# A change to a kernel

A Trainium2 kernel in Tile for eight cores. Each change is traced through the code before it is run; then its result is given, and at the end why.

## The inputs

From the reference program:

~~~python
kernel_name = 'mk_cond_resid_d1_seqx_r2_e96b3f'
_drawn_inputs = setup_float32
def setup_float32(seed: int=0):
    np.random.seed(seed)
    _w = jnp.asarray
    def _rec_inputs():
        import jax
        import jax.numpy as jnp
        _rk = jax.random.key(0)
        x = -0.0003929 + 0.9999 * jax.random.normal(jax.random.fold_in(_rk, 1), (128, 128, 512), jnp.float32)
        _lenS = 128 - jax.random.randint(jax.random.fold_in(_rk, 7), (128,), 0, max(1, 128 // 4) + 1, jnp.int32)
        _lenS2 = 128 - jax.random.randint(jax.random.fold_in(_rk, 8), (128,), 0, max(1, 128 // 4) + 1, jnp.int32)
        cond_2048 = 0.00782532 + 1.00527 * jax.random.normal(jax.random.fold_in(_rk, 11), (128, 1024), jnp.float32)
        return (x, cond_2048)
    x, cond_2048 = _rec_inputs()
    def _L0_cond_setup():
        import jax, jax.numpy as jnp
        import numpy as np
        B, S, D_MODEL, D_INNER, D_STATE = (4, 2048, 512, 1024, 16)
        key = jax.random.key(0)
        ks = jax.random.split(key, 12)
        inp = {'x': jax.random.normal(ks[0], (B, S, D_MODEL), jnp.float32), 't_emb': jax.random.normal(ks[1], (B, D_INNER), jnp.float32), 'W_in': jax.random.normal(ks[2], (2 * D_INNER, D_MODEL), jnp.float32) * 0.02, 'W_conv': jax.random.normal(ks[3], (D_INNER, 1, 4), jnp.float32) * 0.1, 'b_conv': jnp.zeros((D_INNER,), jnp.float32), 'ln_g': jnp.ones((D_INNER,), jnp.float32), 'ln_b': jnp.zeros((D_INNER,), jnp.float32), 'W_xproj': jax.random.normal(ks[4], (3 * D_STATE, D_INNER), jnp.float32) * 0.02, 'W_dt': jax.random.normal(ks[5], (D_STATE, D_STATE), jnp.float32) * 0.01, 'b_dt': jax.random.uniform(ks[6], (D_STATE,), jnp.float32) * 0.1, 'A_log': jax.random.normal(ks[7], (D_STATE,), jnp.float32) * 0.1, 'D': jnp.ones((D_INNER,), jnp.float32) * 0.1, 'W_out': jax.random.normal(ks[8], (D_MODEL, D_INNER), jnp.float32) * 0.02}
        return inp
    _L0_cond_all = _L0_cond_setup()
    _L0_cond_in = {k: v for k, v in _L0_cond_all.items() if k in ('W_in', 'W_conv', 'b_conv', 'ln_g', 'ln_b', 'W_xproj', 'W_dt', 'b_dt', 'A_log', 'D', 'W_out')}
    del _L0_cond_all
    return {'x': x, 'cond_2048': cond_2048, 'L0_cond_W_in': _L0_cond_in['W_in'], 'L0_cond_W_conv': _L0_cond_in['W_conv'], 'L0_cond_b_conv': _L0_cond_in['b_conv'], 'L0_cond_ln_g': _L0_cond_in['ln_g'], 'L0_cond_ln_b': _L0_cond_in['ln_b'], 'L0_cond_W_xproj': _L0_cond_in['W_xproj'], 'L0_cond_W_dt': _L0_cond_in['W_dt'], 'L0_cond_b_dt': _L0_cond_in['b_dt'], 'L0_cond_A_log': _L0_cond_in['A_log'], 'L0_cond_D': _L0_cond_in['D'], 'L0_cond_W_out': _L0_cond_in['W_out']}
def setup_float32(seed=0):
    import zlib
    import numpy as np
    out = dict(_drawn_inputs(seed))
    spreads = {'L0_cond_b_conv': (0.0, 0.1),
     'L0_cond_ln_g': (1.0, 0.2),
     'L0_cond_ln_b': (0.0, 0.1),
     'L0_cond_D': (0.10000000149011612, 0.6)}
    factors = {'L0_cond_W_dt': 34.564, 'L0_cond_b_dt': 27.367, 'L0_cond_A_log': 8.0}
    for name, (base, spread) in spreads.items():
        noise = np.random.default_rng([zlib.crc32(name.encode()), seed]).standard_normal(out[name].shape)
        drawn = base * np.exp(spread * noise) if base else spread * noise
        out[name] = jnp.asarray(drawn.astype(out[name].dtype))
    for name, factor in factors.items():
        out[name] = (out[name] * factor).astype(out[name].dtype)
    return out
def setup_inputs():
    return {k: jnp.asarray(v).astype(jnp.bfloat16) for k, v in setup_float32(0).items()}
~~~

## The kernel

This version passes the check below.

~~~python
from contextlib import ExitStack
import ml_dtypes
import numpy as np
import concourse.bass as bass
from concourse import mybir
from concourse.dve_ops import TENSOR_ADD_SAT
F32 = mybir.dt.float32
F16 = mybir.dt.float16
BF16 = mybir.dt.bfloat16
ACT = mybir.ActivationFunctionType
ALU = mybir.AluOpType
NB = 16
S = 128
DM = 512
DI = 1024
TB = 16
NK = S // TB
PREFIX = "L0_cond_"
def input_shard_spec():
    eight = ("core_a", "core_b", "hbm")
    return {"x": (eight, None, None), "cond_2048": (eight, None)}
def _constants():
    p = np.arange(128)
    j, tq, b = p // 32, (p // 8) % 4, p % 8
    t = tq * 4 + j
    dp = np.zeros((128, 4, 128), np.float16)
    for s in range(4):
        dp[(p + 32 * s) % 128, s, p] = 1
    pi = np.zeros((128, 128), np.float32)
    pi[p, t * 8 + b] = 1
    m48 = np.zeros((128, 48), np.float32)
    m48[:32, :32] = np.eye(32)
    rep = np.zeros((128, 128), np.float32)
    rep[p[:16], :] = (np.arange(128)[None, :] % 16 == np.arange(16)[:, None])
    ind = np.zeros((128, 2, 16, 8), np.float32)
    for r in range(16):
        ind[r, r // 8, :, r % 8] = 1
    first = [("idb", np.eye(128)), ("piT", pi.T)]
    part = [("ind", ind.reshape(128, 256))]
    half = [
        ("dp", dp.reshape(128, 512)),
        ("mtok", b[:, None] == np.arange(8)),
        ("rt", t[:, None] == np.arange(16)),
        ("mbd", (p // 16)[:, None] == np.arange(8)),
        ("mt4", tq[:, None] == np.arange(4)),
        ("m32", (p % 32)[:, None] == np.arange(32)),
    ]
    brain = [
        ("pi", pi),
        ("m48", m48),
        ("rep", rep),
    ]
    return first, half, brain, part
def kernel(tc, ins, outs):
    nc = tc.nc
    ctx = ExitStack()
    with ctx:
        _body(ctx, tc, nc, ins, outs)
def _body(ctx, tc, nc, ins, outs):
    x, cond = ins["x"], ins["cond_2048"]
    W = {k[len(PREFIX):]: v for k, v in ins.items() if k.startswith(PREFIX)}
    out = outs[0]
    cst = ctx.enter_context(tc.sbuf_pool(name="cst", bufs=1))
    wrk = ctx.enter_context(tc.sbuf_pool(name="wrk", bufs=2))
    hp = ctx.enter_context(tc.sbuf_pool(name="hp", bufs=16))
    pu = ctx.enter_context(tc.psum_pool(name="pu", bufs=3))
    pb = ctx.enter_context(tc.psum_pool(name="pb", bufs=2))
    C = {}
    parts3 = _constants()
    def load_const(i, nm, dt, npdt, eng):
        arr = np.concatenate([np.asarray(v, np.float32) for _, v in parts3[i]], axis=1).astype(npdt)
        t_ = cst.tile(list(arr.shape), dt, name="k_" + nm)
        eng.dma_start(out=t_[:], in_=nc.inline_tensor(arr, name="c_" + nm)[:])
        o = 0
        for n, v in parts3[i]:
            C[n] = t_[:, o:o + v.shape[1]]
            o += v.shape[1]
    early = [True]
    flip = [0]
    def bank(dtype=F32):
        n = 512 if dtype == F32 else 1024
        if early[0]:
            flip[0] += 1
            if flip[0] % 5 > 1:
                return pu.tile([128, 2 * n], dtype, name="u", tag="u")[:, 0:n]
        return pb.tile([128, n], dtype, name="bank", tag="bank")[:, :]
    WT = []
    def fetch_win(r):
        wt = hp.tile([128, 2, DM], BF16, name="wt", tag="h0", bufs=16)
        nc.sync.dma_start(out=wt[:], in_=W["W_in"][r * 128:(r + 2) * 128, :].rearrange("(a p) d -> p a d", p=128))
        WT.append((r, wt))
    ones = hp.tile([128, 128], F16, name="ones", tag="h1", bufs=16)
    nc.vector.memset(ones[:], 1.0)
    gb = cst.tile([128, DI], BF16, name="gb")
    nc.vector.memset(gb[:], 0.0)
    half = cst.tile([128, 2], F32, name="half")
    nc.vector.memset(half[:], 0.5)
    warm = cst.tile([128, 2], F32, name="warm")
    load_const(0, "ci", BF16, ml_dtypes.bfloat16, nc.sync)
    idb = C["idb"]
    wcr = hp.tile([8, 512], BF16, name="wcr", tag="h1", bufs=16)
    nc.scalar.dma_start(out=wcr[:], in_=W["W_conv"][:, :, :].rearrange("(o p) a q -> o (p a q)", p=128))
    load_const(1, "ch", F16, np.float16, nc.gpsimd)
    dp = C["dp"].rearrange("p (s n) -> p s n", s=4)
    fetch_win(0)
    xs = [wrk.tile([128, 2, DM], BF16, name="x", tag="x", bufs=4)]
    xq = x[:, :, :].rearrange("(g b) t d -> b t g d", g=2)
    for b, eng in enumerate((nc.scalar, nc.gpsimd, nc.sync, nc.scalar, nc.gpsimd, nc.sync, nc.scalar, nc.gpsimd)):
        eng.dma_start(out=xs[0][b::8, :, :], in_=xq[b, 0:TB])
    fetch_win(2)
    load_const(3, "cp", BF16, ml_dtypes.bfloat16, nc.gpsimd)
    cnd = cst.tile([16, DI], BF16, name="cnd")
    nc.gpsimd.dma_start(out=cnd[:], in_=cond[:, :])
    vrow = hp.tile([24, 128], BF16, name="vrow", tag="h1", bufs=16)
    for i, n in enumerate(("ln_g", "ln_b", "b_conv")):
        nc.scalar.dma_start(out=vrow[8 * i:8 * i + 8, :], in_=W[n][:].rearrange("(o p) -> o p", p=128))
    nc.scalar.activation(warm[:], half[:], ACT.Silu)
    fetch_win(4)
    fetch_win(6)
    load_const(2, "cb", BF16, ml_dtypes.bfloat16, nc.sync)
    wx = hp.tile([48, DI], BF16, name="wx", tag="h1", bufs=16)
    nc.sync.dma_start(out=wx[:], in_=W["W_xproj"][:, :])
    nc.sync.dma_start(out=C["m48"][32:48, 32:48], in_=W["W_dt"][:, :].rearrange("a b -> b a"), allow_slow_non_contiguous=True)
    small = cst.tile([16, 2], BF16, name="small")
    nc.sync.dma_start(out=small[:, 0:1], in_=W["b_dt"][:].unsqueeze(1), allow_slow_non_contiguous=True)
    nc.sync.dma_start(out=small[:, 1:2], in_=W["A_log"][:].unsqueeze(1), allow_slow_non_contiguous=True)
    nc.gpsimd.dma_start(out=gb[16:17, :], in_=W["ln_g"][:].unsqueeze(0))
    nc.gpsimd.dma_start(out=gb[17:18, :], in_=W["ln_b"][:].unsqueeze(0))
    winT = cst.tile([128, 4, 2 * DI], BF16, name="winT")
    woutT = cst.tile([128, 8, DM], BF16, name="woutT")
    dbc = cst.tile([128, DI], BF16, name="dbc")
    nc.gpsimd.dma_start(out=dbc[:], in_=W["D"][:].partition_broadcast(128))
    xdr = [nc.dram_tensor(f"xrel{k}", [2, 128, DM], BF16) for k in range(NK)]
    def relay_x(k):
        if k < NK:
            for g in range(2):
                nc.sync.dma_start(out=xdr[k][g].rearrange("(t b) d -> b t d", b=8), in_=x[g * 8:g * 8 + 8, k * TB:(k + 1) * TB, :])
    def load_x(k):
        t_ = wrk.tile([128, 2, DM], BF16, name="x", tag="x", bufs=4)
        nc.sync.dma_start(out=t_[:], in_=xdr[k][:, :, :].rearrange("g p d -> p g d"))
        xs.append(t_)
    relay_x(1)
    wp = cst.tile([128, 8, 49], F16, name="wp")
    nc.vector.memset(wp[:], 1.0)
    zero16 = cst.tile([128, 16], F32, name="zero16")
    nc.vector.memset(zero16[:], 0.0)
    minus1 = cst.tile([128, 2, 16], F32, name="minus1")
    nc.vector.memset(minus1[:], -1.0)
    xr = cst.tile([128, 8, 2, 19, 8], F16, name="xr")
    nc.gpsimd.memset(xr[:, :, :, 0:3, :].rearrange("p c g t b -> p (c g) (t b)"), 0.0)
    NW = 2
    WYs, MSs = [], []
    for i in range(NW):
        ms = cst.tile([128, 2, 128], F16, name=f"ms{i}")
        nc.gpsimd.memset(ms[:], 0.0)
        MSs.append(ms)
        wy = cst.tile([128, 2, 16, 32], F16, name=f"wy{i}")
        nc.gpsimd.memset(wy[:], 0.0)
        WYs.append(wy)
    hzero = hp.tile([128, DI], F16, name="h", tag="h1", bufs=16)
    nc.gpsimd.memset(hzero[:], 0.0)
    cvec = cst.tile([128, 56], F32, name="cvec")
    lng, lnb, bcv = cvec[:, 0:8], cvec[:, 8:16], cvec[:, 16:24]
    diagw = cst.tile([128, 8, 4, 128], F16, name="diagw")
    dg = cst.tile([128, 8, 128], F16, name="dg")
    mt4 = cst.tile([128, 4], F32, name="mt4")
    wraw = cst.tile([128, 8, 48], F16, name="wraw")
    srow = cst.tile([128, 2, 48], F32, name="srow")
    bda = cst.tile([128, 2], F32, name="bda")
    bB = hp.tile([128, 8, 128], F16, name="bB", tag="h1", bufs=16)
    def turn_win():
        r, wt = WT.pop(0)
        pt = bank(BF16)
        for a in range(2):
            for kd in range(4):
                nc.tensor.transpose(pt[:, (kd * 2 + a) * 128:(kd * 2 + a + 1) * 128], wt[:, a, kd * 128:(kd + 1) * 128], idb)
        if early[0] and r % 4:
            nc.vector.tensor_copy(out=winT[:, :, r * 128:(r + 2) * 128], in_=pt.rearrange("p (k c) -> p k c", k=4))
        else:
            nc.scalar.copy(out=winT[:, :, r * 128:(r + 2) * 128], in_=pt.rearrange("p (k c) -> p k c", k=4))
    def warm_up():
        ps = bank()
        for _ in range(9):
            nc.tensor.matmul(ps, lhsT=ones[:], rhs=ones[:].unsqueeze(1).to_broadcast([128, 4, 128]), start=True, stop=True)
    def taps():
        pt = bank(BF16)
        for q in range(4):
            nc.tensor.transpose(pt[:, 8 * q:8 * q + 8], wcr[:].rearrange("o (p q) -> o q p", q=4)[:, q, :], idb[0:8, 0:8])
        nc.vector.tensor_copy(out=cvec[:, 24:56], in_=pt[:, 0:32])
    def diagonals(c):
        for q in range(4):
            nc.vector.tensor_scalar(out=diagw[:, c, q, :], in0=dp[:, 0, :], scalar1=cvec[:, 24 + q * 8 + c:25 + q * 8 + c], scalar2=None, op0=ALU.mult)
    def vectors():
        pt = bank(BF16)
        nc.tensor.transpose(pt[:, 0:24], vrow[:], idb[0:24, 0:24])
        nc.vector.tensor_copy(out=cvec[:, 0:24], in_=pt[:, 0:24])
        nc.vector.tensor_copy(out=mt4[:], in_=C["mt4"])
        nc.gpsimd.tensor_copy(out=bB[:], in_=lnb.unsqueeze(2).to_broadcast([128, 8, 128]))
        for c in range(8):
            nc.gpsimd.tensor_tensor(out=dg[:, c, :], in0=dp[:, 0, :], in1=lng[:, c:c + 1].to_broadcast([128, 128]), op=ALU.mult)
    def project_weights():
        wps = bank()
        for c in range(8):
            nc.tensor.matmul(wps[:, c * 48:(c + 1) * 48], lhsT=wx[:, c * 128:(c + 1) * 128], rhs=C["m48"][0:48, :], start=True, stop=True)
        nc.vector.tensor_copy(out=wraw[:], in_=wps[:, 0:384].rearrange("p (c m) -> p c m", c=8))
        nc.vector.tensor_tensor(out=wp[:, :, 0:48], in0=wraw[:], in1=lng.unsqueeze(2).to_broadcast([128, 8, 48]), op=ALU.mult)
    def more_weights():
        srp = bank()
        for c in range(8):
            nc.tensor.matmul(srp[:, 0:48], lhsT=ones[:], rhs=wp[:, c, 0:48], start=(c == 0), stop=(c == 7))
        for c in range(8):
            nc.tensor.matmul(srp[:, 64:112], lhsT=bB[:, c, :], rhs=wraw[:, c, :], start=(c == 0), stop=(c == 7))
        nc.vector.tensor_copy(out=srow[:], in_=srp[:, 0:128].rearrange("p (a m) -> p a m", a=2)[:, :, 0:48])
        bap = bank()
        nc.tensor.matmul(bap[:, 0:2], lhsT=C["rep"][0:16, :], rhs=small[:], start=True, stop=True)
        nc.vector.tensor_copy(out=bda[:, 0:1], in_=bap[:, 0:1])
        nc.scalar.activation(bda[:, 1:2], bap[:, 1:2], ACT.Tanh)
        nc.vector.tensor_scalar(out=bda[:, 1:2], in0=bda[:, 1:2], scalar1=-0.01, scalar2=None, op0=ALU.mult)
    def piece(pe, act=0.0, pool=0.0, need=None, mark=None):
        return pe, act, pool, need, mark
    wts = []
    def fetch_late():
        for r in range(8, 16, 2):
            fetch_win(r)
        for r in range(4):
            wt = hp.tile([128, DI], BF16, name="wt", tag="h0", bufs=16)
            nc.sync.dma_start(out=wt[:], in_=W["W_out"][r * 128:(r + 1) * 128, :])
            wts.append(wt)
    def late_weights():
        for r in range(4):
            yield piece(0.55, 0.95, need=("w", r))
            turn_win()
        for r in range(4):
            yield piece(0.55, 0.95, need=("w", 4 + r))
            pt = bank(BF16)
            for c in range(8):
                nc.tensor.transpose(pt[:, c * 128:(c + 1) * 128], wts[r][:, c * 128:(c + 1) * 128], idb)
            nc.scalar.copy(out=woutT[:, :, r * 128:(r + 1) * 128], in_=pt.rearrange("p (c m) -> p c m", c=8))
    ST = {}
    def front(k):
        st = ST[k] = {}
        yield piece(0.55, 0.95, need=("x", k), mark=("xT", k))
        if k == 0:
            warm_up()
            turn_win()
            taps()
        pt = bank(BF16)
        for kd in range(4):
            for g in range(2):
                nc.tensor.transpose(pt[:, (kd * 2 + g) * 128:(kd * 2 + g + 1) * 128], xs[k][:, g, kd * 128:(kd + 1) * 128], C["piT"])
        xT = st["xT"] = wrk.tile([128, 4, 2, 128], BF16, name="xT", tag="xT", bufs=4)
        if k == 0:
            nc.vector.tensor_copy(out=xT[:].rearrange("p a b c -> p (a b c)"), in_=pt)
        else:
            nc.scalar.copy(out=xT[:].rearrange("p a b c -> p (a b c)"), in_=pt)
        if k == 0:
            diagonals(0)
            diagonals(1)
        xc = st["xc"] = wrk.tile([128, 8, 2, 224], F16, name="xc", tag="xc", bufs=2)
        def conv(cp):
            ps = bank()
            for a in range(2):
                c = cp * 2 + a
                for g in range(2):
                    for q in range(4):
                        nc.tensor.matmul(ps[:, a * 256 + g * 128:a * 256 + (g + 1) * 128], lhsT=diagw[:, c, q, :],
                                         rhs=xr[:, c, g, q:q + 16, :].rearrange("p (u j) b -> p j u b", j=4), start=(q == 0), stop=(q == 3))
            for a in range(2):
                c = cp * 2 + a
                nc.scalar.activation(xc[:, c, :, 96:224], ps[:, a * 256:(a + 1) * 256].rearrange("p (g n) -> p g n", g=2), ACT.Silu, bias=bcv[:, c:c + 1])
            if k == 0:
                for a in range(2):
                    c = cp * 2 + a
                    nc.gpsimd.tensor_copy(out=xc[:, c, :, 0:96], in_=xc[:, c, :, 128:224])
            elif cp == 3:
                nc.scalar.dma_start(out=xc[:, :, :, 0:96].rearrange("p c g n -> p (c g) n"), in_=xc[:, :, :, 128:224].rearrange("p c g n -> p (c g) n"))
        for cp in range(4):
            if k == 0:
                if cp < 3:
                    turn_win()
                if cp == 1:
                    vectors()
            yield piece(-0.58, need=("xT", k))
            ps = bank()
            for a in range(2):
                c = cp * 2 + a
                o = ps[:, a * 256:(a + 1) * 256]
                for kd in range(4):
                    for g in range(2):
                        nc.tensor.matmul(o[:, g * 128:(g + 1) * 128], lhsT=winT[:, kd, c * 128:(c + 1) * 128], rhs=xT[:, kd, g, :].rearrange("p (j u b) -> p u j b", u=4, j=4), start=(kd == 0 and g == 0 and a == 0), stop=(kd == 3), skip_group_check=True)
                if a == 0:
                    yield piece(0.84, 0.5, mark=("xr", k, cp))
            dst = xr[:, cp * 2:cp * 2 + 2, :, 3:19, :].rearrange("p c g t b -> p (c g) t b")
            src = ps.rearrange("p (e t b) -> p e t b", e=4, t=16)
            for a in range(2):
                c = cp * 2 + a
                nc.tensor.matmul(ps[:, a * 256:(a + 1) * 256], lhsT=cnd[:, c * 128:(c + 1) * 128], rhs=C["ind"][0:16, :], start=False, stop=True, skip_group_check=True)
            if early[0]:
                nc.vector.tensor_copy(out=dst, in_=src)
                if k == 0 and cp < 3:
                    diagonals(2 * cp + 2)
                    diagonals(2 * cp + 3)
            else:
                nc.scalar.copy(out=dst, in_=src)
            if cp:
                yield piece(1.1, 0.75, need=("xr", k, cp - 1))
                conv(cp - 1)
        yield piece(1.1, 0.75, need=("xr", k, 3), mark=("xc", k))
        if k == 0:
            project_weights()
            more_weights()
        conv(3)
        yield piece(1.4, 0.2, 0.45, need=("xc", k), mark=("pr", k))
        ps = bank()
        psv = ps.rearrange("p (g n) -> p g n", g=2)
        for g in range(2):
            for c in range(8):
                for j in range(4):
                    blk = xc[:, c, g, 96 + 32 * j:128 + 32 * j]
                    nc.tensor.matmul(psv[32 * j:32 * j + 32, g, 0:32], lhsT=blk, rhs=blk, start=(c == 0 and g == 0), stop=(c == 7), skip_group_check=True)
            for c in range(8):
                nc.tensor.matmul(psv[:, g, 32:81], lhsT=xc[:, c, g, 96:224], rhs=wp[:, c, :], start=False, stop=(c == 7), skip_group_check=True)
        pr = st["pr"] = wrk.tile([128, 2, 81], F32, name="pr", tag="pr", bufs=1)
        nc.scalar.copy(out=pr[:], in_=psv[:, :, 0:81])
        if k + 1 < NK:
            nc.gpsimd.tensor_copy(out=xr[:, :, :, 0:3, :].rearrange("p c g t b -> p (c g) (t b)"),
                                  in_=xr[:, :, :, 16:19, :].rearrange("p c g t b -> p (c g) (t b)"))
    def back(k):
        st = ST[k]
        xc, pr = st["xc"], st["pr"]
        yield piece(0, 0, 2.9, need=("pr", k), mark=("b0", k))
        fast = early[0]
        ve = nc.vector if fast else nc.gpsimd
        e2 = wrk.tile([128, 2], F32, name="e2", tag="e2")
        junk = wrk.tile([128, 2, 32], F32, name="jd", tag="jd", bufs=1)
        if fast:
            for g in range(2):
                nc.vector.tensor_tensor_reduce(out=junk[:, g, :], in0=pr[:, g, 0:32], in1=C["m32"], scale=1.0 / DI, scalar=0.0, op0=ALU.mult, op1=ALU.add, accum_out=e2[:, g:g + 1])
        else:
            nc.gpsimd.tensor_tensor(out=junk[:], in0=pr[:, :, 0:32], in1=C["m32"].unsqueeze(1).to_broadcast([128, 2, 32]), op=ALU.mult)
            for g in range(2):
                nc.scalar.activation(junk[:, g, :], junk[:, g, :], ACT.Copy, scale=1.0 / DI, accum_out=e2[:, g:g + 1])
        sv = wrk.tile([128, 4, 2], F32, name="sv", tag="sv")
        ms = MSs[k % NW]
        ve.tensor_scalar(out=sv[:, 0, :], in0=pr[:, :, 80], scalar1=-1.0 / DI, scalar2=1.0, op0=ALU.mult, op1=ALU.mult)
        ve.tensor_tensor(out=sv[:, 3, :], in0=sv[:, 0, :], in1=sv[:, 0, :], op=ALU.mult)
        ve.tensor_tensor(out=sv[:, 3, :], in0=e2[:], in1=sv[:, 3, :], op=ALU.subtract)
        ve.tensor_scalar(out=sv[:, 3, :], in0=sv[:, 3, :], scalar1=0.0, scalar2=1e-5, op0=ALU.max, op1=ALU.add)
        nc.gpsimd.tensor_tensor(out=sv[:, 1, :], in0=sv[:, 3, :], in1=half[:], op=ALU.pow)
        wide = [128, 2, 48]
        q = wrk.tile(wide, F32, name="q", tag="q")
        q2 = wrk.tile(wide, F32, name="q2", tag="q2")
        ve.tensor_tensor(out=q[:], in0=srow[:, 0, :].unsqueeze(1).to_broadcast(wide), in1=sv[:, 0, :].unsqueeze(2).to_broadcast(wide), op=ALU.mult)
        ve.tensor_tensor(out=q[:], in0=q[:], in1=pr[:, :, 32:80], op=ALU.add)
        yield piece(0, 0, 1.8, need=("b0", k), mark=("b1", k))
        if fast:
            nc.vector.reciprocal(out=sv[:, 2, :], in_=sv[:, 1, :])
        else:
            nc.gpsimd.tensor_tensor(out=sv[:, 2, :], in0=sv[:, 1, :], in1=minus1[:, 0, 0:2], op=ALU.pow)
        ve.tensor_copy(out=ms[:, :, 16:19], in_=sv[:, 0:3, :].rearrange("p a g -> p g a"))
        ve.tensor_tensor(out=q2[:], in0=srow[:, 1, :].unsqueeze(1).to_broadcast(wide), in1=sv[:, 1, :].unsqueeze(2).to_broadcast(wide), op=ALU.mult)
        ve.tensor_tensor(out=q[:], in0=q[:], in1=q2[:], op=ALU.add)
        ve.tensor_tensor(out=q[:], in0=q[:], in1=sv[:, 2, :].unsqueeze(2).to_broadcast(wide), op=ALU.mult)
        yield piece(0.5, 0.6, need=("b1", k), mark=("b2", k))
        pm = bank()
        for gh in range(4):
            nc.tensor.matmul(pm[:, gh * 128:(gh + 1) * 128], lhsT=ms[:, gh // 2, :], rhs=dp[:, (4 - gh) % 4, :], start=True, stop=True)
        msT = wrk.tile([128, 512], F16, name="msT", tag="msT", bufs=1)
        nc.scalar.copy(out=msT[:], in_=pm)
        pr2 = bank()
        for gh in range(4):
            nc.tensor.matmul(pr2[:, gh:gh + 1], lhsT=dp[:, (4 - gh) % 4, :], rhs=ms[:, gh // 2, 18:19], start=True, stop=True)
        rs = wrk.tile([128, 4], F32, name="rs", tag="rs")
        nc.scalar.copy(out=rs[:], in_=pr2[:, 0:4])
        yield piece(1.1, 1.15, need=("b2", k))
        xn = st["xn"] = [wrk.tile([128, 2, 512], F16, name=f"xn{g}", tag=f"xn{g}", bufs=2) for g in range(2)]
        n2 = wrk.tile([128, 4], F32, name="n2", tag="n2")
        for gh in range(4):
            g, h = gh // 2, gh % 2
            ps = bank()
            for c4 in range(4):
                c = h * 4 + c4
                nc.tensor.matmul(ps[:, c4 * 128:(c4 + 1) * 128], lhsT=xc[:, c, g, (3 - gh) * 32:(3 - gh) * 32 + 128], rhs=dg[:, c, :], start=(c4 == 0), stop=False, skip_group_check=True)
            nc.tensor.matmul(ps, lhsT=msT[:, gh * 128:(gh + 1) * 128], rhs=gb[:, h * 512:(h + 1) * 512], start=False, stop=True, skip_group_check=True)
            nc.scalar.activation(xn[g][:, h, :], ps, ACT.Copy, scale=rs[:, gh:gh + 1])
            if gh == 1:
                yield piece(1.1, 2.45, need=("b2", k))
        for gh in range(4):
            g, h = gh // 2, gh % 2
            jk = wrk.tile([128, 512], BF16, name="jk", tag="jk", bufs=1)
            if fast and h:
                nc.vector.tensor_tensor_reduce(out=jk[:], in0=xn[g][:, h, :], in1=xn[g][:, h, :], scale=1.0, scalar=0.0, op0=ALU.mult, op1=ALU.add, accum_out=n2[:, gh:gh + 1])
            else:
                nc.scalar.activation(jk[:], xn[g][:, h, :], ACT.Square, accum_out=n2[:, gh:gh + 1])
            if gh == 1:
                yield piece(0, 1.4, mark=("b5", k))
        n2b = wrk.tile([128, 4], BF16, name="n2b", tag="n2b")
        nc.scalar.copy(out=n2b[:], in_=n2[:])
        yield piece(0.15, 0.1, 0.75, need=("b5", k), mark=("b6", k))
        pn = bank()
        for gh in range(4):
            nc.tensor.matmul(pn[:, gh // 2:gh // 2 + 1], lhsT=dp[:, gh, :], rhs=n2b[:, gh:gh + 1], start=(gh % 2 == 0), stop=(gh % 2 == 1))
        sB = wrk.tile([128, 2], F32, name="sB", tag="sB")
        nc.scalar.copy(out=sB[:], in_=pn[:, 0:2])
        nc.gpsimd.tensor_tensor(out=sB[:], in0=sB[:], in1=half[:], op=ALU.pow)
        yield piece(0, 0, 2.1, need=("b6", k), mark=("b7", k))
        ve.tensor_scalar(out=sB[:], in0=sB[:], scalar1=1.0, scalar2=1.0, op0=ALU.min, op1=ALU.mult)
        ve.tensor_tensor(out=q[:, :, 0:16], in0=q[:, :, 0:16], in1=sB[:].unsqueeze(2).to_broadcast([128, 2, 16]), op=ALU.mult)
        L = wrk.tile([128, 2, 3, 128], F16, name="L", tag="L", bufs=1)
        for g in range(2):
            ve.tensor_tensor(out=L[:, g, :, :].rearrange("p s (b d) -> p s b d", b=8),
                                    in0=q[:, g, :].rearrange("p (s d) -> p s d", s=3).unsqueeze(2).to_broadcast([128, 3, 8, 16]),
                                    in1=C["mtok"].unsqueeze(1).unsqueeze(3).to_broadcast([128, 3, 8, 16]), op=ALU.mult)
        yield piece(0.2, 0.6, need=("b7", k), mark=("b8", k))
        sc = bank()
        scp = sc[:, 0:96].rearrange("p (g s t) -> p g s t", g=2, s=3)
        for g in range(2):
            for s_ in range(3):
                nc.tensor.matmul(scp[:, g, s_, :], lhsT=L[:, g, s_, :], rhs=C["rt"], start=True, stop=True)
        av = wrk.tile([128, 2, 16], F32, name="av", tag="av")
        nc.scalar.activation(av[:], scp[:, :, 2, :], ACT.Tanh, bias=bda[:, 0:1])
        scv = wrk.tile([128, 2, 2, 16], F32, name="scv", tag="scv")
        nc.scalar.copy(out=scv[:], in_=scp[:, :, 0:2, :])
        nc.scalar.activation(av[:], av[:], ACT.Copy, scale=bda[:, 1:2], bias=1.0)
        yield piece(0, 0, 2.6, need=("b8", k), mark=("b9", k))
        P = st["P"] = wrk.tile([128, 2, 16], F32, name="P", tag="P")
        for g in range(2):
            init = 1.0 if k == 0 else ST[k - 1]["P"][:, g, 15:16]
            nc.vector.tensor_tensor_scan(out=P[:, g, :], data0=av[:, g, :], data1=zero16[:], initial=init, op0=ALU.mult, op1=ALU.add)
        rP = wrk.tile([128, 2, 16], F32, name="rP", tag="rP")
        nc.vector.reciprocal(out=rP[:], in_=P[:])
        BT = wrk.tile([128, 2, 16], F32, name="BT", tag="BT")
        ve.tensor_tensor(out=BT[:], in0=scv[:, :, 0, :], in1=rP[:], op=ALU.mult)
        Lt = wrk.tile([128, 2, 224], F16, name="Lt", tag="Lt", bufs=1)
        for g in range(2):
            for lo, n, j0 in ((96, 4, 0), (0, 3, 1)):
                ve.tensor_tensor(out=Lt[:, g, lo:lo + 32 * n].rearrange("p (j u b) -> p j u b", j=n, u=4),
                                        in0=BT[:, g, :].rearrange("p (u j) -> p j u", j=4)[:, j0:j0 + n, :].unsqueeze(3).to_broadcast([128, n, 4, 8]),
                                        in1=C["mbd"].unsqueeze(1).unsqueeze(1).to_broadcast([128, n, 4, 8]), op=ALU.mult)
        hl = st["hl"] = wrk.tile([128, 2, 2, 16], F32, name="hl", tag="hl")
        ve.tensor_scalar(out=hl[:, 0], in0=rP[:], scalar1=10.0, scalar2=1.0, op0=ALU.mult, op1=ALU.mult)
        ve.tensor_scalar(out=hl[:, 1], in0=rP[:], scalar1=-10.0, scalar2=1.0, op0=ALU.mult, op1=ALU.mult)
        yield piece(0.5, 1.9, 1.8, need=("b9", k))
        pw = bank()
        for gh in range(4):
            nc.tensor.matmul(pw[:, gh * 128:(gh + 1) * 128], lhsT=Lt[:, gh // 2, (3 - gh) * 32:(3 - gh) * 32 + 128], rhs=dp[:, 0, :], start=True, stop=True)
        WU = st["WU"] = wrk.tile([128, 4, 4, 128], F16, name="WU", tag="WU")
        for u in range(4):
            nc.scalar.activation(WU[:, :, u, :], pw.rearrange("p (a n) -> p a n", a=4), ACT.Copy, scale=mt4[:, u:u + 1])
        st["wy"] = True
        CP = wrk.tile([128, 2, 16], F32, name="CP", tag="CP")
        nc.gpsimd.tensor_tensor(out=CP[:], in0=scv[:, :, 1, :], in1=P[:], op=ALU.mult)
        WY = st["WY"] = WYs[k % NW]
        for g in range(2):
            for u in range(4):
                nc.gpsimd.tensor_tensor(out=WY[:, g, u * 4:u * 4 + 4, u * 8:u * 8 + 8],
                                        in0=CP[:, g, u * 4:u * 4 + 4].unsqueeze(2).to_broadcast([128, 4, 8]),
                                        in1=C["mbd"].unsqueeze(1).to_broadcast([128, 4, 8]), op=ALU.mult)
    def inject(k, t, g):
        st = ST[k]
        u_ = pu.tile([128, DI], F32, name="u", tag="u")
        for h in range(2):
            gh = g * 2 + h
            r = 32 * ((t + gh) % 4)
            nc.tensor.matmul(u_[:, h * 512:(h + 1) * 512], lhsT=st["WU"][r:r + 32, gh, t // 4, :], rhs=st["xn"][g][r:r + 32, h, :], start=True, stop=True)
        return u_
    def burst(k, t):
        return [inject(k, t, g) for g in range(2)]
    def scan(k, t, g, u_):
        st = ST[k]
        hs = st.setdefault("h", {})
        prev = hzero if (k == 0 and t == 0) else (hs[t - 1, g] if t else ST[k - 1]["h"][TB - 1, g])
        hn = hs[t, g] = hp.tile([128, DI], F16, name=f"h{g}", tag=f"h{g}", bufs=16)
        nc.vector.custom_op(TENSOR_ADD_SAT, out=hn[:], in0=prev[:], in1=u_[:], s0=st["hl"][:, 0, g, t:t + 1], s1=st["hl"][:, 1, g, t:t + 1])
    def scan_step(k, t, us):
        for g in range(2):
            scan(k, t, g, us[g])
    def make_xd(k, g, h):
        xd = ST[k].setdefault("xd", {})
        if h == 0:
            xd[g] = wrk.tile([128, 2, 512], F16, name=f"xd{g}", tag=f"xd{g}", bufs=1)
        nc.gpsimd.tensor_tensor(out=xd[g][:, h, :], in0=ST[k]["xn"][g][:, h, :], in1=dbc[:, h * 512:(h + 1) * 512], op=ALU.mult)
    evs = [nc.dram_tensor(f"ev{i}", [8, 128, 2 * DM], BF16) for i in range(NK - 1)]
    ov = out[:, :, :].rearrange("(r g b) (k t) d -> k r g t b d", r=8, g=2, k=NK)
    ovb = out[:, :, :].rearrange("(r g b) (k t) d -> k g b t r d", r=8, g=2, k=NK)
    def y_rows(ps, k, g, h, us, first, fresh=False):
        st = ST[k]
        if first:
            nc.tensor.matmul(ps, lhsT=dp[:, g * 2 + h, :], rhs=st["xd"][g][:, h, :], start=True, stop=False, skip_group_check=True)
        for u in us:
            for j in range(4):
                t = u * 4 + j
                nc.tensor.matmul(ps[32 * j:32 * j + 32, :], lhsT=st["WY"][:, g, t, :], rhs=st["h"][t, g][:, h * 512:(h + 1) * 512], start=(fresh and u == us[0]), stop=(u == us[-1]), skip_group_check=True)
    def first_y(k):
        st = ST[k]
        st["ya"] = []
        for g in range(2):
            for h in range(2):
                yield piece(1.0, 0.5, need=("h", k, 0), mark=("first", k, g, h))
                ps = bank()
                y_rows(ps, k, g, h, (0, 1), True)
                ya = wrk.tile([128, 512], F16, name="ya", tag="ya", bufs=5)
                nc.scalar.copy(out=ya[:], in_=ps)
                st["ya"].append(ya)
    def second_y(k):
        st = ST[k]
        st["yb"] = []
        for g in range(2):
            for h in range(2):
                yield piece(0.72, 0.5, 1.1, need=("h", k, 1))
                ps = bank()
                y_rows(ps, k, g, h, (2, 3), False, True)
                y2 = wrk.tile([128, 512], F16, name="y2", tag="y2", bufs=4)
                nc.scalar.copy(out=y2[:], in_=ps)
                ya = st["ya"][g * 2 + h]
                nc.gpsimd.tensor_tensor(out=ya[:], in0=ya[:], in1=y2[:], op=ALU.add)
    def gates(k, mult):
        st = ST[k]
        st["sg"] = []
        for g in range(2):
            sg = wrk.tile([128, 2, 512], BF16, name="sg", tag="sg")
            st["sg"].append(sg)
            for h in range(2):
                yield piece(1.0, 0.5, 1.1 if mult else 0, need=("xT", k), mark=("yb", k, g))
                ps = bank()
                for kd in range(4):
                    nc.tensor.matmul(ps, lhsT=st["xT"][:, kd, g, :], rhs=winT[:, kd, DI + h * 512:DI + (h + 1) * 512], start=(kd == 0), stop=(kd == 3))
                nc.scalar.activation(sg[:, h, :], ps, ACT.Silu)
                if mult:
                    yb = wrk.tile([128, 512], BF16, name="yb", tag="yb", bufs=5)
                    nc.gpsimd.tensor_tensor(out=yb[:], in0=st["ya"][g * 2 + h][:], in1=sg[:, h, :], op=ALU.mult)
                    st["yb"].append(yb)
    def turn_z(k, g):
        st = ST[k]
        pt = bank(BF16)
        for c in range(8):
            nc.tensor.transpose(pt[:, c * 128:(c + 1) * 128], st["yb"][g * 2 + c // 4][:, (c % 4) * 128:(c % 4 + 1) * 128], C["pi"])
        zT = wrk.tile([128, 8, 128], BF16, name="zT", tag="zT")
        st.setdefault("zT", {})[g] = zT
        return pt, zT[:].rearrange("p a b -> p (a b)")
    def project(k, g, ps, cs, residual):
        if residual:
            nc.tensor.matmul(ps, lhsT=idb, rhs=xs[k][:, g, :], start=True, stop=False)
        for c in cs:
            nc.tensor.matmul(ps, lhsT=ST[k]["zT"][g][:, c, :], rhs=woutT[:, c, :], start=(c == 0 and not residual), stop=(c == 7))
    def phase3(k):
        st = ST[k]
        yield from gates(k, True)
        for g in range(2):
            yield piece(0.55, 0.95, need=("yb", k, g), mark=("zT", k, g))
            pt, zf = turn_z(k, g)
            nc.scalar.copy(out=zf, in_=pt)
        st["ot"] = wrk.tile([128, 2, DM], BF16, name="ot", tag="ot")
        for g in range(2):
            yield piece(-1.08, need=("zT", k, g))
            ps = bank()
            project(k, g, ps, range(4), False)
            yield piece(1.08, 0.5, 1.1, mark=("ot", k))
            project(k, g, ps, range(4, 8), False)
            of = wrk.tile([128, DM], F32, name="of", tag="of", bufs=1)
            nc.scalar.copy(out=of[:], in_=ps)
            nc.gpsimd.tensor_tensor(out=st["ot"][:, g, :], in0=of[:], in1=xs[k][:, g, :], op=ALU.add)
    def gather(k):
        yield piece(0, need=("ot", k))
        ot, ev = ST[k]["ot"], evs[k]
        with tc.collective(replica_groups=[list(range(8))], shared_outs=[ev[:, :, :]], sems=1) as cc:
            (recv,) = cc.sems
            cc.remote_dma_broadcast_einops(ev[:, :, :], ot[:].rearrange("p g d -> p (g d)"), remote_sem=recv, repeat="R p f -> S R p f", strict_dest=False)
            cc.wait_inc(recv, 16, acquire=[ev[:, :, :]])
        for r in range(8):
            for g in range(2):
                nc.sync.dma_start(out=ov[k, r, g], in_=ev[r, :, g * DM:(g + 1) * DM].rearrange("(t b) d -> t b d", b=8))
    every = winT[:].rearrange("p a b -> p (a b)").rearrange("p (g r d) -> p g r d", g=2, r=8)
    def drain(*gens):
        gens = list(gens)
        while gens:
            for g_ in list(gens):
                if next(g_, None) is None:
                    gens.remove(g_)
    def chain(*gens):
        for g_ in gens:
            yield from g_
    FAR = 1e9
    class Clock:
        def __init__(self):
            self.pe = self.act = self.pool = 0.0
            self.ends = [0.0, 0.0, 0.0]
            self.banks = [0.0, 0.0]
            self.is_open = False
            self.marks = {}
        def start(self, piece, need=True):
            begin = self.pe
            if need and piece[3]:
                begin = max(begin, self.marks.get(piece[3], FAR))
            return begin if self.is_open or not piece[0] else max(begin, self.banks[0])
        def run(self, piece):
            pe, act, pool, _, mark = piece
            begin = end = self.start(piece)
            if pe:
                self.pe = end = begin + abs(pe)
                self.is_open = pe < 0
            if act:
                self.act = end = max(self.act, end + 0.15) + act
            if pe > 0:
                self.banks = [self.banks[1], end + 0.15]
            if pool:
                self.pool = end = max(self.pool, end + 0.15) + pool
            if mark:
                self.marks[mark] = end + 0.15
        def inject(self, back, cost):
            self.pe = max(self.pe, self.ends[-back] + 0.1) + cost
            return self.pe
        def scan(self, ready, extra=0.0):
            self.ends = self.ends[1:] + [max(self.ends[-1], ready + 0.15) + 1.26 + extra]
    class Streams:
        def __init__(self, clock):
            self.clock = clock
            self.gens, self.open, self.spent = [], None, 0.0
        def add(self, gen, cost, head=0.0, side=False):
            self.gens.append([gen, head, 1.0 / cost, side, next(gen)])
        def __bool__(self):
            return bool(self.gens)
        def step(self, deadline=None, side=True, only=None):
            gens = [self.open] if self.open else [e for e in self.gens if side or not e[3]]
            if only in gens:
                gens = [only]
            if not gens:
                return None
            def order(e_):
                wait = self.clock.start(e_[4]) - self.clock.start(e_[4], False) - 0.1
                if e_[4][2] and not e_[3]:
                    wait = max(wait, self.clock.pool - self.clock.pe - 3.0)
                return max(wait, 0.0), not e_[3], e_[1]
            e = min(gens, key=order)
            if self.clock.start(e[4]) >= FAR:
                return None
            now = e[4]
            if deadline is not None and self.clock.start(now) + abs(now[0]) > deadline:
                return None
            self.clock.run(now)
            if not e[3]:
                self.spent += abs(now[0])
            e[1] += abs(now[0]) * e[2]
            self.open = e if now[0] < 0 else None
            e[4] = next(e[0], None)
            if e[4] is None:
                self.gens.remove(e)
            return "side" if e[3] else True
    E = mybir.EngineType
    with tc.manual_schedule(engines={E.PE, E.DVE, E.Pool, E.Activation}):
        drain(front(0))
        load_x(1)
        relay_x(2)
        chain_ = back(0)
        next(chain_)
        f1 = front(1)
        next(f1)
        fill = {0: 1, 2: 1, 4: 1, 6: 1, 7: 1, 8: 1, 9: 1}
        n = 0
        while True:
            more = next(chain_, None)
            for _ in range(fill.get(n, 0)):
                next_f1 = next(f1, None)
            if more is None:
                break
            n += 1
        early[0] = False
        clock = Clock()
        def resumed(first, gen):
            yield first
            yield from gen
        def ends_of(k):
            yield from second_y(k)
            yield from phase3(k)
            yield from gather(k)
        def stream_a():
            yield from late_weights()
            for k in range(NK - 1):
                if k:
                    yield from ends_of(k - 1)
                yield from first_y(k)
            yield from ends_of(NK - 2)
        us = burst(0, 0)
        ready = [clock.inject(1, 0.2), clock.inject(1, 0.2)]
        fetch_late()
        clock.marks.update({("xT", 0): 0.0, ("xT", 1): 0.0, **{("xr", 1, cp): 0.0 for cp in range(4)}})
        for r in range(8):
            clock.marks["w", r] = 4.0 + 0.8 * r
        streams = Streams(clock)
        streams.add(chain(resumed(next_f1, f1), *(front(k) for k in range(2, NK))), 13.2, -0.36)
        streams.add(stream_a(), 17.5, 0.4)
        sb, sa = streams.gens
        target = 0.0
        for k in range(NK - 1):
            if k + 2 < NK:
                load_x(k + 2)
                relay_x(k + 3)
                clock.marks["x", k + 2] = clock.pe + 4.0
            total = 27.0 if k == 0 else (30.7 if k + 2 < NK else 17.5)
            side = None
            for t in range(TB):
                scan_step(k, t, us)
                for r in ready:
                    clock.scan(r)
                if t == TB // 2:
                    clock.marks["h", k, 0] = max(clock.ends[0] + 0.1, clock.marks["xd", k, 1])
                if side is None and ("pr", k + 1) in clock.marks:
                    side = back(k + 1)
                    streams.add(side, 4.0, 0.0, True)
                limit = 2 if k == 0 else 1
                target += total / TB
                while streams.spent < target + 2.0:
                    did = streams.step(clock.ends[-1] - 0.55, limit > 0)
                    if did is None:
                        break
                    limit -= did == "side"
                if t in (3, 4, 6, 7):
                    g, h = divmod((3, 4, 6, 7).index(t), 2)
                    make_xd(k, g, h)
                    clock.pool = max(clock.pool, clock.ends[-2]) + 1.1
                    clock.marks["xd", k, g] = clock.pool + 0.15
                if t == TB - 1:
                    while "wy" not in ST[k + 1]:
                        if side is None and ("pr", k + 1) in clock.marks:
                            side = back(k + 1)
                            streams.add(side, 4.0, 0.0, True)
                        did = streams.step()
                        assert did
                us = burst(k + (t + 1) // TB, (t + 1) % TB)
                ready = [clock.inject(3, 0.2), clock.inject(2, 0.2)]
            clock.marks["h", k, 1] = clock.ends[-1] + 0.1
            while ("first", k, 1, 1) not in clock.marks:
                assert streams.step(only=sa)
            sa[1], sb[1] = -0.1, sb[1] - 1.0
        k = NK - 1
        st = ST[k]
        st["yb"], st["ot"] = {}, wrk.tile([128, 2, DM], BF16, name="ot", tag="ot")
        half_t = TB // 2
        seq = [(t, g) for t in range(half_t) for g in range(2)] + [(t, g) for g in range(2) for t in range(half_t, TB)]
        queue = {seq[0]: us[0], seq[1]: us[1]}
        streams.add(gates(k, False), 4.0, streams.gens[0][1])
        target = streams.spent
        ys = {}
        cc_stack = ExitStack()
        def multiply(g, h):
            yb = wrk.tile([128, 512], BF16, name="yb", tag="yb", bufs=5)
            nc.vector.tensor_tensor(out=yb[:], in0=ys[g, h], in1=st["sg"][g][:, h, :], op=ALU.mult)
            st["yb"][g * 2 + h] = yb
        def finish_z(g):
            pt, zf = turn_z(k, g)
            nc.scalar.copy(out=zf[:, 0:512], in_=pt[:, 0:512])
            if g:
                nc.vector.tensor_copy(out=zf[:, 512:1024], in_=pt[:, 512:1024])
            else:
                nc.scalar.copy(out=zf[:, 512:1024], in_=pt[:, 512:1024])
        def finish_o(g):
            ps = bank()
            project(k, g, ps, range(8), True)
            nc.scalar.copy(out=st["ot"][:, g, :], in_=ps)
            cc.remote_dma_broadcast_einops(every[:, g], st["ot"][:, g, :], remote_sem=cc.sems[g], repeat="R p f -> S p R f")
        def store(g):
            cc.wait_inc(cc.sems[g], 16, acquire=[every[:, g]])
            for b in range(8):
                (nc.scalar if g and b % 2 else nc.sync).dma_start(out=ovb[k, g, b], in_=every[b::8, g])
        for i, (t, g) in enumerate(seq):
            scan(k, t, g, queue.pop((t, g)))
            clock.scan(ready.pop(0))
            if i + 2 < len(seq):
                queue[seq[i + 2]] = inject(k, *seq[i + 2])
                ready.append(clock.inject(2, 0.3))
            while streams.spent < target + (i + 1) * 17.5 / 20 + 1.0 and streams.step(clock.ends[-1] + 2.0 - 0.1):
                pass
            if i in (6, 9, 12, 15):
                j = (6, 9, 12, 15).index(i)
                make_xd(k, j // 2, j % 2)
            if i == 22:
                while streams.step():
                    pass
                cc = cc_stack.enter_context(tc.collective(replica_groups=[list(range(8))], shared_outs=[every], sems=2))
            if i in (23, 24):
                h = i - 23
                ys[0, h] = bank()
                y_rows(ys[0, h], k, 0, h, range(4), True)
            if i in (24, 25):
                multiply(0, i - 24)
            if i == 26:
                finish_z(0)
            if i == 28:
                finish_o(0)
            if i == 29:
                acc = pu.tile([128, DI], F32, name="u", tag="u")
                for h in range(2):
                    ys[1, h] = acc[:, h * 512:(h + 1) * 512]
                    y_rows(ys[1, h], k, 1, h, range(3), True)
        for h in range(2):
            y_rows(ys[1, h], k, 1, h, (3,), False)
        for h in range(2):
            multiply(1, h)
        finish_z(1)
        finish_o(1)
        store(0)
        store(1)
        cc_stack.close()
~~~

## The check

Each version is built for the chip and then run in the instruction-level simulator with its race detector on. The run must end, and the outputs must be finite and agree with the reference within bounds. A version can fail by a data race, a semaphore race, a deadlock, NaN or inf, wrong values, a read of memory that it has not written, or a refusal by the build. The simulator fills memory that was never written with NaN and refuses most reads of bytes that still belong to an earlier tile. Tile gives a tile its slot at its first write; tiles of one tag take their slots in the order in which the code first writes them, while other ready work may be reordered; a deadlock over slots is found when the kernel is built.

## Change 1, to the kernel above

~~~diff
--- before.py
+++ after.py
@@ -124,8 +124,9 @@
     small = cst.tile([16, 2], BF16, name="small")
     nc.sync.dma_start(out=small[:, 0:1], in_=W["b_dt"][:].unsqueeze(1), allow_slow_non_contiguous=True)
     nc.sync.dma_start(out=small[:, 1:2], in_=W["A_log"][:].unsqueeze(1), allow_slow_non_contiguous=True)
-    nc.gpsimd.dma_start(out=gb[16:17, :], in_=W["ln_g"][:].unsqueeze(0))
-    nc.gpsimd.dma_start(out=gb[17:18, :], in_=W["ln_b"][:].unsqueeze(0))
+    for r in (16, 48):
+        nc.gpsimd.dma_start(out=gb[r:r + 1, :], in_=W["ln_g"][:].unsqueeze(0))
+        nc.gpsimd.dma_start(out=gb[r + 1:r + 2, :], in_=W["ln_b"][:].unsqueeze(0))
     winT = cst.tile([128, 4, 2 * DI], BF16, name="winT")
     woutT = cst.tile([128, 8, DM], BF16, name="woutT")
     dbc = cst.tile([128, DI], BF16, name="dbc")
@@ -357,7 +358,7 @@
             nc.vector.reciprocal(out=sv[:, 2, :], in_=sv[:, 1, :])
         else:
             nc.gpsimd.tensor_tensor(out=sv[:, 2, :], in0=sv[:, 1, :], in1=minus1[:, 0, 0:2], op=ALU.pow)
-        ve.tensor_copy(out=ms[:, :, 16:19], in_=sv[:, 0:3, :].rearrange("p a g -> p g a"))
+        ve.tensor_copy(out=ms[:, :, 16:80].rearrange("p g (e z) -> p g e z", e=2)[:, :, :, 0:3], in_=sv[:, 0:3, :].rearrange("p a g -> p g a").unsqueeze(2).to_broadcast([128, 2, 2, 3]))
         ve.tensor_tensor(out=q2[:], in0=srow[:, 1, :].unsqueeze(1).to_broadcast(wide), in1=sv[:, 1, :].unsqueeze(2).to_broadcast(wide), op=ALU.mult)
         ve.tensor_tensor(out=q[:], in0=q[:], in1=q2[:], op=ALU.add)
         ve.tensor_tensor(out=q[:], in0=q[:], in1=sv[:, 2, :].unsqueeze(2).to_broadcast(wide), op=ALU.mult)
@@ -372,19 +373,24 @@
             nc.tensor.matmul(pr2[:, gh:gh + 1], lhsT=dp[:, (4 - gh) % 4, :], rhs=ms[:, gh // 2, 18:19], start=True, stop=True)
         rs = wrk.tile([128, 4], F32, name="rs", tag="rs")
         nc.scalar.copy(out=rs[:], in_=pr2[:, 0:4])
-        yield piece(1.1, 1.15, need=("b2", k))
+        yield piece(0.85, 1.15, need=("b2", k))
         xn = st["xn"] = [wrk.tile([128, 2, 512], F16, name=f"xn{g}", tag=f"xn{g}", bufs=2) for g in range(2)]
         n2 = wrk.tile([128, 4], F32, name="n2", tag="n2")
-        for gh in range(4):
-            g, h = gh // 2, gh % 2
-            ps = bank()
-            for c4 in range(4):
-                c = h * 4 + c4
-                nc.tensor.matmul(ps[:, c4 * 128:(c4 + 1) * 128], lhsT=xc[:, c, g, (3 - gh) * 32:(3 - gh) * 32 + 128], rhs=dg[:, c, :], start=(c4 == 0), stop=False, skip_group_check=True)
-            nc.tensor.matmul(ps, lhsT=msT[:, gh * 128:(gh + 1) * 128], rhs=gb[:, h * 512:(h + 1) * 512], start=False, stop=True, skip_group_check=True)
-            nc.scalar.activation(xn[g][:, h, :], ps, ACT.Copy, scale=rs[:, gh:gh + 1])
-            if gh == 1:
-                yield piece(1.1, 2.45, need=("b2", k))
+        for g in range(2):
+            pss = [bank() for _ in range(2)]
+            for h in range(2):
+                gh = g * 2 + h
+                for c4 in range(4):
+                    c = h * 4 + c4
+                    nc.tensor.matmul(pss[h][:, c4 * 128:(c4 + 1) * 128], lhsT=xc[:, c, g, (3 - gh) * 32:(3 - gh) * 32 + 128], rhs=dg[:, c, :], start=(c4 == 0), stop=False, skip_group_check=True)
+            for h in range(2):
+                gh = g * 2 + h
+                nc.tensor.matmul(pss[h], lhsT=msT[32 * h:32 * h + 32, gh * 128:(gh + 1) * 128], rhs=gb[32 * h:32 * h + 32, h * 512:(h + 1) * 512], start=False, stop=True, skip_group_check=True)
+            for h in range(2):
+                gh = g * 2 + h
+                nc.scalar.activation(xn[g][:, h, :], pss[h], ACT.Copy, scale=rs[:, gh:gh + 1])
+            if g == 0:
+                yield piece(0.85, 2.45, need=("b2", k))
         for gh in range(4):
             g, h = gh // 2, gh % 2
             jk = wrk.tile([128, 512], BF16, name="jk", tag="jk", bufs=1)
@@ -521,7 +527,7 @@
             sg = wrk.tile([128, 2, 512], BF16, name="sg", tag="sg")
             st["sg"].append(sg)
             for h in range(2):
-                yield piece(1.0, 0.5, 1.1 if mult else 0, need=("xT", k), mark=("yb", k, g))
+                yield piece(1.0, 0.5, 1.1 if mult else 0, need=("xT", k), mark=("yb", k, g) if h else None)
                 ps = bank()
                 for kd in range(4):
                     nc.tensor.matmul(ps, lhsT=st["xT"][:, kd, g, :], rhs=winT[:, kd, DI + h * 512:DI + (h + 1) * 512], start=(kd == 0), stop=(kd == 3))
@@ -545,7 +551,6 @@
             nc.tensor.matmul(ps, lhsT=ST[k]["zT"][g][:, c, :], rhs=woutT[:, c, :], start=(c == 0 and not residual), stop=(c == 7))
     def phase3(k):
         st = ST[k]
-        yield from gates(k, True)
         for g in range(2):
             yield piece(0.55, 0.95, need=("yb", k, g), mark=("zT", k, g))
             pt, zf = turn_z(k, g)
@@ -561,7 +566,7 @@
             nc.scalar.copy(out=of[:], in_=ps)
             nc.gpsimd.tensor_tensor(out=st["ot"][:, g, :], in0=of[:], in1=xs[k][:, g, :], op=ALU.add)
     def gather(k):
-        yield piece(0, need=("ot", k))
+        yield piece(0, need=("ot", k), mark=("out", k))
         ot, ev = ST[k]["ot"], evs[k]
         with tc.collective(replica_groups=[list(range(8))], shared_outs=[ev[:, :, :]], sems=1) as cc:
             (recv,) = cc.sems
@@ -671,6 +676,8 @@
             yield from gen
         def ends_of(k):
             yield from second_y(k)
+            yield from gates(k, True)
+        def rest_of(k):
             yield from phase3(k)
             yield from gather(k)
         def stream_a():
@@ -688,8 +695,9 @@
             clock.marks["w", r] = 4.0 + 0.8 * r
         streams = Streams(clock)
         streams.add(chain(resumed(next_f1, f1), *(front(k) for k in range(2, NK))), 13.2, -0.36)
-        streams.add(stream_a(), 17.5, 0.4)
-        sb, sa = streams.gens
+        streams.add(stream_a(), 11.0, 0.2)
+        streams.add(chain(*(rest_of(k) for k in range(NK - 1))), 5.5)
+        sb, sa, sz = streams.gens
         target = 0.0
         for k in range(NK - 1):
             if k + 2 < NK:
@@ -707,9 +715,9 @@
                 if side is None and ("pr", k + 1) in clock.marks:
                     side = back(k + 1)
                     streams.add(side, 4.0, 0.0, True)
-                limit = 2 if k == 0 else 1
+                limit = 2 if k == 0 or (t > 5 and ("b5", k + 1) not in clock.marks) else 1
                 target += total / TB
-                while streams.spent < target + 2.0:
+                while streams.spent < target + 4.0:
                     did = streams.step(clock.ends[-1] - 0.55, limit > 0)
                     if did is None:
                         break
@@ -731,7 +739,9 @@
             clock.marks["h", k, 1] = clock.ends[-1] + 0.1
             while ("first", k, 1, 1) not in clock.marks:
                 assert streams.step(only=sa)
-            sa[1], sb[1] = -0.1, sb[1] - 1.0
+            while k and ("out", k - 1) not in clock.marks:
+                assert streams.step(only=sz)
+            sa[1], sz[1], sb[1] = -0.1, 0.15, sb[1] - 1.0
         k = NK - 1
         st = ST[k]
         st["yb"], st["ot"] = {}, wrk.tile([128, 2, DM], BF16, name="ot", tag="ot")
~~~

### Trace

Step 1. Hunks in the diff's order.
- `gb` gains rows 48 and 49, copies of `ln_g` and `ln_b`.
- The `ms` copy writes columns 16–18 and 48–50.
- The `back` normalisation takes two `bank()` tiles per g, with K=32 tail matmuls on `msT` and `gb` rows 0–31 and 32–63.
- `gates` sets mark `("yb", k, g)` only for h=1.
- `phase3` loses `gates`; `ends_of` gains it; new `rest_of` holds `phase3` and `gather`.
- `gather` sets mark `("out", k)`.
- `stream_a` costs 11.0 instead of 17.5; a third stream `sz` costs 5.5.
- `limit` and the slack (2.0 to 4.0) change, a loop drains `sz`, and the heads are reset to `-0.1, 0.15`.

Step 2. Is the `ms`/`gb` layout consistent? `16:80` is 64 columns, split with e=2 into z=32, so `0:3` selects 16–18 and 48–50. The source becomes [128,2,1,3], broadcast to [128,2,2,3], and the shapes match. In `pm`, `ms` columns become `msT` rows. Rows 0–31 meet `gb` rows 16 and 17; rows 32–63 meet 48 and 49. Rows 18 and 50 of `gb` stay zero from the memset. `pr2` still reads column 18. The values are unchanged.

Step 3. Do the two row tiles share a PSUM bank? The K=32 matmuls for h=0 and h=1 use different row groups, and the Trainium skill's PSUM page warns about different row tiles in one bank. `pss[0]` and `pss[1]` are separate tiles, hence separate banks. `start=False` follows a `start=(c4 == 0)` in the same bank, so the earlier columns accumulate. This closes.

Step 4. Can two simultaneous `bank()` tiles starve in the early phase, with front(1) half open? Count `flip`. front(0): warm_up 1, turn_win 2, taps 3, pt 4; cp0 5–6; cp1 7–10; cp2 11–13; cp3 14–15; weights 16–18; conv(3) 19; pr 20. front(1) pt is 21. At n=2, pm is 22, pr2 is 23, and front(1)'s open ps is 24, where 24%5=4 means `pu`. At n=3, pss are 25 and 26, remainders 0 and 1, so both are in `pb`, which has two slots. At n=4 they are 27 and 28, both `pu`, beside the open 24: three of three. It fits exactly.

Step 5. After `early[0] = False`, all banks come from `pb`, two slots. `Streams.open` keeps a half-open piece exclusive, so `back` finds no open `pb` tile when it takes two. front(1)'s ps left open at n=9 is number 33, 33%5=3, in `pu`; two slots remain for the injects. No cycle here.

Step 6. Do `rest_of` reads precede their producers? `turn_z(k, g)` needs `("yb", k, g)`, now set at h=1, when both `yb` entries of that g are appended. `sz` is FAR before that. In the drain loop, `("first", k, 1, 1)` implies `gates(k-1)` ran, so `step(only=sz)` has finite marks. `yb` has 5 slots, and `("out", k-1)` is forced before `gates(k)` can begin. That holds for k up to NK-2.

Step 7. The last block runs `streams.add(gates(k, False), 4.0, streams.gens[0][1])` with k=7. `sb` has been exhausted (back(7) needed front(7)'s `pr`), so `gens[0]` is `sa`, head -0.1. `sa` stands at `second_y(6)`, then `gates(6, True)`. Both gates generators write tag `sg`, taken from `wrk` with bufs=2. Each `sg` tile spans both h. The tiles of `gates(7, False)` are read only by `multiply`, at i=24, i=25 and after the loop. Question: in what order are the four `sg` tiles first written?

Step 8. Selection is by `order`: wait, side, head. Heads relative to the start:
- `gates(7)` adds 1.0/4.0 per piece: 0, 0.25, 0.5, 0.75.
- `second_y(6)` adds 0.72/11: 0, 0.065, 0.131, 0.196.
- `gates(6)` adds 1/11: g0h0 at 0.262, g0h1 at 0.353, g1h0 at 0.444, g1h1 at 0.535.

So `gates(7)`'s third piece (g=1, h=0), at 0.5, falls between g1h0 and g1h1 of `gates(6)`. With the old cost 17.5, g1h1 stood at 0.165+0.171=0.336, before 0.5.

Step 9. Could waits change this? Run the clock with the last scan end of k=6 as 0.
- i=0: pe 0.4; second_y 1, gates(7) g0h0, second_y 2.
- i=1: second_y 3. i=2: second_y 4.
- i=3: gates(7) g0h1 (0.25 against 0.262).
- i=4: gates(6) g0h0. i=5: g0h1, pe 8.78, pool 10.68.
- i=6: g1h0, pe 10.08, pool 11.98, spent 7.88.
- i=7: inject gives pe 10.38; the limit is 8·0.875+1=8.0, above 7.88. `sz` waits for mark 10.83, wait about 0.35. g1h1 has head 0.535, gates(7) g1h0 has 0.5; both have wait 0. gates(7) g1h0 ends at 11.38, inside the deadline 11.98, and is chosen.

The pool term in `order` only penalises pieces with pool work, namely those of `sa`. `gates(7)` needs `("xT", 7)`, long set. So waits could only bring `gates(7)` further forward, never behind g1h1.

Step 10. Slots. First writes on ACT: gates(7) g0 takes slot A; gates(6) g0 takes B; gates(6) g1 takes B once the Pool multiplies of g0, already emitted, have finished; gates(7) g1 then needs A or B. A is released only after `multiply(0, h)`, behind later ACT copies and later work. B is released after the last reader of gates(6) g1, the multiply of `sg[:, 1, :]`, which needs the g1h1 `Silu`. That `Silu` is emitted after gates(7) g1h0's `Silu` on Activation, whose order `manual_schedule` fixes. The Trainium skill states ScalarE's queue is strict FIFO. The waiting `Silu` blocks the one that would free its slot: a cycle.

Step 11. Remaining places: `zT` and `ot` keep their order inside `sz`; the i=22 drain empties all generators before the final collective; larger slack only moves pieces earlier. None offers an earlier failure.

Step 12. Forecast: arithmetic and layout look sound, but tag `sg` deadlocks in the last block because the new cost 11.0 lets `gates(7, False)` take its second tile between the two halves of `gates(6, True)`'s g=1 tile. It follows from fixed heads, not timing, so the build is expected to report a slot deadlock.

Verdict before the run: it deadlocks (chance of passing: 6 in 100).

### Result

The version deadlocked.

~~~text
concourse.bass_interp.DeadlockException: Deadlock detected!
Tile sg_6042 (needed by I-6095, InstActivation from kernel.py::534) is waiting for a slot of tag 'sg' (without tag= or offset=, a tile's tag is its name) of pool 'wrk' (bufs=2); all of that tag's slots are held by sg_5960, sg_6069.
Tile bank_6117 (needed by I-6118, InstMatmult from kernel.py::533) is waiting for a slot of tag 'bank' (without tag= or offset=, a tile's tag is its name) of pool 'pb' (bufs=2); all of that tag's slots are held by bank_6090, bank_6106.
If the tiles on a line above must be live at the same time, raise bufs= for their tag or give some of them another tag.
Core 0, ins I-6116, InstTensorCopy from kernel.py::557 deadlocked waiting for instruction I-6095, InstActivation from kernel.py::534 to start in instruction I-6116
Core 0, ins I-6119, InstMatmult from kernel.py::533 deadlocked waiting for instruction I-6118, InstMatmult from kernel.py::533 to start in instruction I-6119
Core 0, ins I-6120, InstMatmult from kernel.py::533 deadlocked waiting for instruction I-6119, InstMatmult from kernel.py::533 to start in instruction I-6120
Core 0, ins I-6122, InstActivation from kernel.py::534 deadlocked waiting for instruction I-6121, InstMatmult from kernel.py::533 to complete in instruction I-6122
Core 0, ins I-6122, InstActivation from kernel.py::534 deadlocked waiting for instruction I-6116, InstTensorCopy from kernel.py::557 to start in instruction I-6122
Core 0, ins I-6124, InstTensorTensor from kernel.py::537 deadlocked waiting for instruction I-6122, InstActivation from kernel.py::534 to complete in instruction I-6124
Core 0, ins I-6125, InstTensorTensor from kernel.py::488 deadlocked waiting for instruction I-6124, InstTensorTensor from kernel.py::537 to start in instruction I-6125
Core 0, ins I-6129, InstMatmult from kernel.py::471 deadlocked waiting for instruction I-6121, InstMatmult from kernel.py::533 to start in instruction I-6129
[cut]
~~~

## Trying a fix

Steps 7 to 10 found this fault. The message fits them: `sg_6042`, first written by I-6095 at line 534, is likely the second tile of `gates(7, False)`, while I-6122 is the `Silu` queued behind it. The repair must keep each `gates(7)` tile behind the same-g tile of `gates(6)`.

~~~diff
--- before.py
+++ after.py
@@ -528,5 +528,5 @@
             st["sg"].append(sg)
             for h in range(2):
-                yield piece(1.0, 0.5, 1.1 if mult else 0, need=("xT", k), mark=("yb", k, g) if h else None)
+                yield piece(1.0, 0.5, 1.1 if mult else 0, need=("xT", k) if mult else ("yb", k - 1, g), mark=("yb", k, g) if h else None)
                 ps = bank()
                 for kd in range(4):
~~~

Without its mark a piece starts at `FAR`, so the second tile of `gates(7)` follows the last `Silu` and multiply of `gates(6)`. Only its own first tile then holds a slot for long. The drain at i=22 still empties every stream before `multiply`, and no SBUF is added. The risks are a different interleaving of the last block and a race or wrong value in the new normalisation that the deadlock hid; both look small. Chance of passing: 87 in 100.

The patched version passed the check.

The run confirms that the patch cures the slot deadlock and that the new normalisation, until then hidden, passes the check; the patched version was not run on a chip. The patch adds more order than needed. "must keep each `gates(7)` tile behind the same-g tile" is false for g=0: only the g=1 tile had to wait. Given up is the freedom to emit the g=0 gates of k=7 before `gates(6)` finishes g=0.

## Why change 1 failed

The deciding rule is Tile's and the message shows it: `sg` in `wrk` has two slots, and a tile keeps its slot until its last reader has run. The order of first writes is that in which the streams emit the pieces.

Before the change the cost 17.5 put g1h1 of `gates(6, True)` at 5.88/17.5 = 0.336, ahead of the 0.5 of the third `gates(7, False)` piece. Only the heads protected these lines; no mark did.

On a chip. The build stops while the instructions are being ordered, so no program exists and nothing reaches a chip.

The trace in hindsight. The forecast of a deadlock was right. Steps 7 to 10 decided it; step 8's 0.444, 0.5 and 0.535 recount, and so do the bank numbers up to 33 in steps 4 and 5. One clause of step 9 is wrong: pieces with Pool work are not only those of `sa`, since `phase3` in `sz` also yields `piece(1.08, 0.5, 1.1, mark=("ot", k))`. The conclusion stands, because `gates(7, False)` has no Pool work and so is not penalised.

Step 9 also rests on an unstated assumption, that the matrix clock is at most 0.1 past the last scan when the block begins, though the drain loops before it may push it on. Only the times of step 9 depend on that: `gates(7, False)` never waits for a mark in this block, so its piece at 0.5 is taken before the one at 0.535 in any case. The failing run settled the slot order; the run of the patched version then passed with the layout of step 2 and the banks of steps 3 to 5 unchanged.

To carry over. When a change alters a stream's cost or moves pieces between interleaved generators, merge the pieces by hand, by wait and then by head, for every tag that two of them share. Check that no generator first writes a tile while every slot of its tag can be released only by work that is emitted later behind that write.
